# A change to a kernel

A Trainium2 kernel in raw Bass. Each change is traced through the code before it is run; then its result is given, and at the end why.

## The inputs

The reference program's inputs, by name, type and shape:

~~~text
L0_attn_a_x: float32 [4, 2048, 256]
L0_attn_a_Wq: float32 [256, 256]
L0_attn_a_bq: float32 [256]
L0_attn_a_Wk: float32 [256, 256]
L0_attn_a_bk: float32 [256]
L0_attn_a_Wv: float32 [256, 256]
L0_attn_a_bv: float32 [256]
L0_attn_a_Wo: float32 [256, 256]
L0_attn_a_bo: float32 [256]
L0_attn_b_W_KQV: float32 [768, 256]
L0_attn_b_W_O: float32 [256, 256]
L0_ffn_scores: float32 [1024, 8]
L0_ffn_expert_weights: float32 [1024, 2]
L0_ffn_expert_indices: int32 [1024, 2]
L0_ffn_w1: float32 [8, 256, 1024]
L0_ffn_w2: float32 [8, 1024, 256]
L0_ffn_bias: float32 [256]
~~~

## The kernel

This version passes the check below. Parts that the changes do not touch are left out, as marked.

~~~python
from contextlib import ExitStack
import numpy as np
import concourse.bass as bass
from concourse import mybir
F32 = mybir.dt.float32
BF16 = mybir.dt.bfloat16
I32 = mybir.dt.int32
ALU = mybir.AluOpType
ACT = mybir.ActivationFunctionType
AX_X = mybir.AxisListType.X
P = 128
B, L, D = 4, 2048, 256
H, DH = 16, 16
KD = D // P
TT = L // P
QW = 512
NQ = L // QW
E, FF, TOPK = 8, 1024, 2
FT = 1024
NFT = FT // P
NF = FF // P
ET = 2 * P
ETILES = (FT * TOPK + E * (ET - 1)) // ET
assert ETILES % 2
J = NFT * TOPK
ROUTED = 2
EPS = 1e-5
MASKED = -1e30
LOWEST = -3.0e38
SLOTS = 4
GROUP = 4
NPART = 6
Q_PARTS = (0, 0, 0, 1, 1, 2)
K_PARTS = (0, 1, 2, 0, 1, 0)
POS = 12
UNITS = sum(4 * (qt + 1) for qt in range(NQ))
BLOCKS = sum(4 * (qt + 1) for qt in range(NQ))
LOADS = 2 * NPART
CONSTS = 16 * 15
BLOCK = [(qt, kb, max(0, P * (kb - 4 * qt))) for qt in reversed(range(NQ)) for kb in range(4 * qt + 4)]
UNIT = [(qb, kc, QW if kc < qt else P * (qb - 4 * qt + 1))
        for qt in reversed(range(NQ)) for qb in range(4 * qt, 4 * qt + 4) for kc in range(qt + 1)]
HI_UNITS = sum(1 for qb, _, _ in UNIT if qb >= TT // 2)
LO, HI = -1, -2
LO_STEP, HI_STEP = 5, 32
FIRST_LO = next(n for n, x in enumerate(BLOCK) if x[0] == 1)
def stream(with_next):
    return [([n] if with_next else []) + ([LO] if n == LO_STEP else []) +
            ([HI] if with_next and n == HI_STEP else []) for n in range(BLOCKS)]
FIRST_HI = 36
FIRST_STREAM = list(range(FIRST_HI)) + [HI] + list(range(FIRST_HI, UNITS))
ITEMS = UNITS + 2
MBANKS = 3
assert ITEMS % MBANKS == 0
LAST_GROUP = {3: 3, 6: 2, 8: 1, 9: 0}
FIRST_GROUP = {0: 3, 4: 2, 7: 1, 9: 0}
GROUPS = BLOCKS // 4
ROT = 8
PV_LAG = 6
SUM_STEP, TURN_STEP = 5, 7
ACC_STEP = {19: 3, 31: 2, 39: 1}
def steps_of(h):
    return [(0, n) for n in range(ROT, BLOCKS)] + [(1, n) for n in range(ROT)]
def projections():
    seq = [("q", u) for u in range(2 * NQ)] + [("v", t) for t in range(TT // 2)]
    rest = [x for i in range(TT // 2) for x in (("v", TT // 2 + i), ("q", 2 * NQ + i))]
    done = 0
    for i, x in enumerate(rest):
        seq.append(x)
        while done < len(FIRST_STREAM) * (i + 1) // len(rest):
            seq.append(("m", done))
            done += 1
    return seq
PROJECTIONS = projections()
JOBS = [x for x in PROJECTIONS if x[0] != "m"]
def build(nc, x_in, w_a, wo_a, bqk_a, bv_a, bo_a, w_b, wo_b, tri_in, ramp_in, cos_t, sin_t, q_pos, k_pos, ones_rows,
          ident_in, mask_in, sel_in, e_w, e_idx, w1, w2, fbias, out):
    x_a = nc.dram_tensor("x_after_a", (B * L, D), F32, kind="Internal").ap()
    x_raw = nc.dram_tensor("x_before_ffn", (B * FT, D), F32, kind="Internal").ap()
    xs = nc.dram_tensor("rows_by_expert", (ETILES * ET, D), F32, kind="Internal").ap()
    ys = nc.dram_tensor("ffn_by_expert", (ETILES * ET, D), F32, kind="Internal").ap()
    with ExitStack() as ctx:
        def sb(name, shape, dt=F32):
            return ctx.enter_context(nc.sbuf_tensor(name, shape, dt))
        def sem(name):
            return ctx.enter_context(nc.semaphore(name))
        xb = sb("xb", [P, TT, D])
        xn = sb("xn", [P, TT, D])
        xT_f = sb("xT", [P, KD * L])
        parts_f = sb("parts", [P, 12 * L // 2])
        stack_f = sb("stacks", [P, 2 * SLOTS * L // 2])
        v_all = sb("v_all", [P, TT, D])
        v_head = sb("v_head", [P, 2, TT, 2 * DH])
        probs = sb("probs", [P, 8, QW])
        acc_sb = sb("acc_sb", [P, NQ, QW])
        osum = sb("osum", [P, QW])
        wqkv = sb("wqkv", [P, KD, 5 * D])
        wo = sb("wo", [P, KD, D])
        cosb = sb("cosb", [P, L])
        sinb = sb("sinb", [P, L])
        fb_bc = sb("fb_bc", [P, D])
        bqk = sb("bqk", [P, 2, KD])
        identf = sb("identf", [P, P])
        identb = sb("identb", [P, P], BF16)
# ... lines 105 to 114 left out
        rstd = sb("rstd", [P, TT])
        part_max = sb("part_max", [P, TT, NQ])
        negmax = sb("negmax", [P, TT])
        cres = sb("cres", [P, 2, TT // 2])
        cpart = sb("cpart", [P, 2, 3, TT // 2], BF16)
        crow = sb("crow", [3 * TT // 2, 2, P], BF16)
        recip = sb("recip", [P, NQ, 4])
        ewt = sb("ewt", [P, NFT, TOPK])
        eix = sb("eix", [P, NFT, TOPK], I32)
        slot_of = sb("slot_of", [P, J], I32)
        expert_of = sb("expert_of", [P, ETILES], I32)
        bv_bc, bo_bc = wqkv[:, 0, 3 * D:4 * D], wqkv[:, 0, 4 * D:5 * D]
        xT = xT_f[:, :].rearrange("p (k n) -> p k n", k=KD)
        oh = xT_f[:, :].rearrange("p (t d) -> p t d", d=D)
        parts = parts_f[:, :].bitcast(BF16).rearrange("p (a n) -> p a n", n=L)
        stacks = stack_f[:, :].bitcast(BF16).rearrange("p (a n) -> p a n", n=L)
        qf, res, rot1, rot2 = (probs[:, 2 * i:2 * i + 2, :] for i in range(4))
        tri, all_ones = probs[:, 1, 0:P], probs[:, 1, P:2 * P]
        choice = probs[:, 0, 0:J]
        onehot, before, rank = (probs[:, 2 + i, 0:E * J].rearrange("p (e j) -> p e j", e=E) for i in range(3))
        n_of, tiles_of, tiles_to, base_of = (probs[:, 5, i * E:(i + 1) * E] for i in range(4))
        slot_f, expert_f, ramp = (probs[:, 6, i * J:i * J + n] for i, n in enumerate((J, ETILES, ETILES)))
        o_t = acc_sb[:, :, 0:D]
        staged = parts_f[:, 12 * L // 2 - TT * D:].rearrange("p (t d) -> p t d", d=D)
        w1_sb = stack_f[:, 0:2 * KD * FF].rearrange("p (s k f) -> p s k f", s=2, k=KD)
        w2_sb = stack_f[:, 2 * KD * FF:].rearrange("p (s f d) -> p s f d", s=2, f=NF)
        hid = parts_f[:, 0:NF * ET].rearrange("p (f n) -> p f n", f=NF)
        xs_sb, xsT, ys_sb = (parts_f[:, NF * ET + i * 4 * D:NF * ET + (i + 1) * 4 * D]
                             .rearrange("p (s c n) -> p s c n", s=2, c=2) for i in range(3))
        picked = v_all
        def part(proj, half, i):
            return parts[:, (half * 2 + proj) * 3 + i, :]
        def q_stack(s):
            return stacks[:, 2 * s, :]
        def k_stack(s):
            return stacks[:, 2 * s + 1, :]
        ps_s = ctx.enter_context(nc.psum_tensor("ps_s", [P, 3, QW], F32))
        ps_m = ctx.enter_context(nc.psum_tensor("ps_m", [P, MBANKS, QW], F32))
        ps_acc = ctx.enter_context(nc.psum_tensor("ps_acc", [P, QW], F32))
        ps_o = ctx.enter_context(nc.psum_tensor("ps_o", [P, QW], F32))
        c_ps = [ps_m[:, i, 0:P // 2].bitcast(BF16) for i in range(MBANKS)]
        def ring(i):
            return (ps_s[:, 0, :], ps_s[:, 1, :], ps_s[:, 2, :], ps_acc[:, :])[i % 4]
        y_bank = (ps_m[:, 2, 0:D], ps_o[:, 0:D])
        def s_bank(j, n):
            return (n + j) % 3, (1, 4, 4)[n] if j == 0 and n < 3 else 3
        passed = sem("passed")
        consts_in = sem("consts_in")
        weights_in = sem("weights_in")
        xb_in = sem("xb_in")
        xn_in = sem("xn_in")
        x_stored = sem("x_stored")
        ones_in = sem("ones_in")
        q_scaled = sem("q_scaled")
        stack_in = [sem(f"stack_in{s}") for s in range(SLOTS)]
        rows_in = [[sem(f"rows_in{g}{s}") for s in range(SLOTS)] for g in range(2)]
        dve_step = sem("dve_step")
        pool_step = sem("pool_step")
        var_ready = sem("var_ready")
        sd_ready = sem("sd_ready")
        rstd_out = sem("rstd_out")
        xn_ready = sem("xn_ready")
        xn_turned = sem("xn_turned")
        xT_ready = sem("xT_ready")
        v_mm = sem("v_mm")
        v_ready = sem("v_ready")
        qk_mm = sem("qk_mm")
        rotated = sem("rotated")
        roped = sem("roped")
# ... lines 184 to 200 left out
        o_norm = sem("o_norm")
        stack_free = sem("stack_free")
        ot_mm = sem("ot_mm")
        ot_out = sem("ot_out")
# ... lines 205 to 211 left out
        table_ready = sem("table_ready")
        xs_zeroed = sem("xs_zeroed")
        xs_scattered = sem("xs_scattered")
        xs_in = [sem("xs_in0"), sem("xs_in1")]
# ... lines 216 to 226 left out
        c_row = (POS + 16 * NPART, 16 * NPART)
        assert H == TT == 4 * NQ
        def upto(per, ly, b16, n, more=0):
            return b16 * per + (per * (ly * B * H + n) + more)
        def item_count(ly, hb, h, at):
            if h is None:
                return upto(ITEMS, ly, hb, 0, at)
            return upto(ITEMS, ly, hb, h, len(FIRST_STREAM) + at)
        def turned(ly, b16, n):
            return b16 + (ly * B * TT + n)
        def item_at(more, n):
            return sum(len(x) for x in stream(more)[:n])
        def freed(ly, b16, kind, i):
            return ((res_out, rotated)[ly] if kind == "q" else v_ready,
                    b16 + (i + 1 if ly and kind == "q" else ly * B * TT + i + 1))
        block = ctx.enter_context(nc.Block())
        @block.sync
        def _(sp):
            for dst, src in ((identf[:, :], ident_in[0]), (identb[:, :], ident_in[1]), (mask[:, :], mask_in[0]), (early[:, :], mask_in[1]),
                             (sel[:, :], sel_in), (bv_bc, bv_a), (bo_bc, bo_a), (fb_bc[:, :], fbias),
                             (bqk[:, :, :], bqk_a), (tri, tri_in), (ramp, ramp_in), (cosb[:, :], cos_t), (sinb[:, :], sin_t),
                             (ewt[:, :, :], e_w.rearrange("(t p) k -> p t k", p=P)),
                             (eix[:, :, :], e_idx.rearrange("(t p) k -> p t k", p=P))):
                sp.dma_start(dst, src).then_inc(consts_in, 16)
            def weights(ly):
                w, w_o = ((w_a, wo_a), (w_b, wo_b))[ly]
                n = w.shape[1]
                sp.dma_start(wqkv[:, :, 0:n], w.rearrange("(k p) n -> p k n", p=P)).then_inc(weights_in, 16)
                sp.dma_start(wo[:, :, :], w_o.rearrange("(k p) n -> p k n", p=P)).then_inc(weights_in, 16)
                for s in range(SLOTS):
                    sp.dma_start(k_stack(s)[c_row[ly]:c_row[ly] + 3, :], ones_rows).then_inc(ones_in, 16)
            def load_stack(ly, b16, h):
                s = h % SLOTS
                half, r = h // 8, 16 * (h % 8)
                sp.wait_ge(stack_free, upto(1, ly, b16, h, 1))
                sp.sem_inc(passed, 1)
                if h % 8 == 0:
                    sp.wait_ge(qk_split, upto(1, ly, b16, 8 * half + 8))
                for stack, source, proj in ((q_stack(s), Q_PARTS, 0), (k_stack(s), K_PARTS, 1)):
                    for g, i in enumerate(source):
                        to = prod_row[ly] + 16 * g
                        sp.dma_start(stack[to:to + 16, :], part(proj, half, i)[r:r + 16, :]).then_inc(stack_in[s], 16)
                if ly == 0:
                    sp.dma_start(q_stack(s)[0:POS, :], q_pos[h]).then_inc(stack_in[s], 16)
                    sp.dma_start(k_stack(s)[0:POS, :], k_pos[h]).then_inc(stack_in[s], 16)
            def load_rows(ly, b16, h, g):
                s = h % SLOTS
                first = (TT // 2 * P, 0)[g]
                if g:
                    before = item_count(ly, b16, h, LO_STEP + 1 if h + 1 < H else 0)
                elif h == 0:
                    before = item_count(ly, b16, None, FIRST_HI)
                else:
                    before = item_count(ly, b16, h - 1, HI_STEP + 2)
                sp.wait_ge(item_used, before + 1)
                for i in range(3):
                    row = q_stack(s)[c_row[ly] + i:c_row[ly] + i + 1, first:first + TT // 2 * P]
                    sp.dma_start(row, crow[TT // 2 * i:TT // 2 * (i + 1), g, :]).then_inc(rows_in[g][s], 16)
            def rows_of(x, b, n=TT):
                return x.rearrange("(b t p) d -> p b t d", p=P, t=n)[:, bass.ds(b, 1), :, :]\
                    .rearrange("p o t d -> p (o t) d")
            sp.wait_ge(pool_step, 3)
            for i in range(2):
                rows = slice(i * (ETILES * ET // 2), (i + 1) * (ETILES * ET // 2))
                sp.dma_start(xs[rows, :].rearrange("(p t) d -> p (t d)", p=P), xT_f[:, 0:ETILES * ET // 2 // P * D])\
                    .then_inc(xs_zeroed, 16)
            def expert_weights(i, s):
                e = sp.value_load(expert_of[0:1, bass.ds(i, 1)], min_val=0, max_val=E - 1)
                sp.dma_start(w1_sb[:, s, :, :], w1[bass.ds(e, 1), :, :]
                             .rearrange("o (k p) f -> p (o k) f", p=P)).then_inc(ew_in[s], 16)
                sp.dma_start(w2_sb[:, s, :, :], w2[bass.ds(e, 1), :, :]
                             .rearrange("o (f p) d -> p (o f) d", p=P)).then_inc(ew_in[s], 16)
            def slots(x, i):
                return x.rearrange("(i c p) d -> p i c d", p=P, c=2)[:, bass.ds(i, 1), :, :]\
                    .rearrange("p o c d -> p (o c) d")
            def store_ys(ly, i, s):
                sp.wait_ge(ys_out, 2 * i + (ly * 2 * ETILES + 3))
                sp.sem_inc(passed, 1)
                sp.dma_start(slots(ys, i), ys_sb[:, s, :, :]).then_inc(ys_stored[s], 16)
            stored = 32 * B + 16
            def batch(ly, b, last):
                b16 = b * TT
                x_from = (x_in, x_a)[ly]
                for h in range(3):
                    load_stack(ly, b16, h)
                load_rows(ly, b16, 0, 0)
                load_rows(ly, b16, 0, 1)
                sp.wait_ge(x_stored, b * 32 + (ly * stored + 1))
                sp.sem_inc(passed, 1)
                sp.dma_start(xb[:, :, :], rows_of(x_from, b)).then_inc(xb_in, 16)
                sp.wait_ge(xn_turned, turned(ly, b16, TT))
                sp.sem_inc(passed, 1)
                if last:
                    sp.dma_start(xn[:, 0:NFT, :], rows_of(x_raw, ROUTED, NFT)).then_inc(xn_in, 16)
                else:
                    sp.dma_start(xn[:, :, :], rows_of(x_from, b + 1)).then_inc(xn_in, 16)
                for h in range(H):
                    if h + 3 < H:
                        load_stack(ly, b16, h + 3)
                    if h + 1 < H:
                        load_rows(ly, b16, h + 1, 0)
                        load_rows(ly, b16, h + 1, 1)
                if last:
                    sp.wait_ge(stack_free, upto(1, ly, b16, H, SLOTS))
                    sp.wait_ge(table_ready, 2)
                    expert_weights(0, 0)
                    expert_weights(1, 1)
                sp.wait_ge((x_ready, y_added)[ly], upto(1, ly, b16, TT))
                sp.sem_inc(passed, 1)
                sp.dma_start(rows_of(x_raw, b, NFT), xb[:, 0:NFT, :]).then_inc(x_stored, 16)
                sp.wait_ge(x_staged, upto(1, ly, b16, TT))
                sp.sem_inc(passed, 1)
                sp.dma_start(rows_of((x_a, out)[ly], b), staged).then_inc(x_stored, 16)
            for ly in range(2):
                weights(ly)
                if ly == 0:
                    sp.dma_start(xn[:, :, :], rows_of(x_in, 0)).then_inc(xn_in, 16)
                with sp.Fori(0, B - 1) as b:
                    batch(ly, b, False)
                batch(ly, B - 1, True)
                for s in range(2):
                    if s == 0:
                        sp.wait_ge(xs_scattered, (ly + 1) * 16 * J)
                    sp.dma_start(xs_sb[:, s, :, :], slots(xs, s)).then_inc(xs_in[s], 16)
                sp.wait_ge(x_stored, ly * stored + 32 * B + 1)
                sp.dma_start(xb[:, 0:NFT, :], rows_of(x_raw, ROUTED, NFT)).then_inc(xb_in, 16)
                if ly == 0:
                    sp.dma_start(xn[:, :, :], rows_of(x_a, 0)).then_inc(xn_in, 16)
                def next_tile(i, s):
                    sp.wait_ge(fy_mm, 2 * i + (ly * 2 * ETILES - 2))
                    sp.sem_inc(passed, 1)
                    sp.dma_start(xs_sb[:, s, :, :], slots(xs, i)).then_inc(xs_in[s], 16)
                    expert_weights(i, s)
                    store_ys(ly, i - 2, s)
                with sp.Fori(1, ETILES // 2) as ip:
                    for s in range(2):
                        next_tile(2 * ip + s, s)
                next_tile(ETILES - 1, 0)
                store_ys(ly, ETILES - 2, 1)
                store_ys(ly, ETILES - 1, 0)
                sp.wait_ge(ffn_out, (ly + 1) * NFT)
                to = (x_a, out)[ly][ROUTED * L:ROUTED * L + FT, :].rearrange("(t p) d -> p t d", p=P)
                sp.dma_start(to, xb[:, 0:NFT, :]).then_inc(x_stored, 16)
                sp.wait_ge(x_stored, (ly + 1) * stored + 1)
        @block.gpsimd
        def _(pool):
            pool.memset(v_head[:, :, :, :], 1.0).then_inc(pool_step, 1)
            pool.memset(zeros[:, :], 0.0).then_inc(pool_step, 1)
            pool.memset(xT_f[:, :], 0.0).then_inc(pool_step, 1)
            pool.wait_ge(pool_step, 3)
            steps = 3
            per_group = 3
            def copy_v_head(slot, h):
                pool.sem_inc(passed, 1)
                pool.tensor_copy(v_head[:, slot, :, 0:DH], v_all[:, :, bass.ds(DH * h, DH)])\
                    .then_inc(v_head_ready, 1)
            def split_max(ly, hb, h, g):
                cols = (slice(TT // 2, TT), slice(0, TT // 2))[g]
                pool.wait_ge(m_ready, upto(2, ly, hb, h, g + 1))
                pool.sem_inc(passed, 1)
                pool.tensor_copy(cpart[:, g, 0, :], negmax[:, cols]).then_inc(pool_step, 1)
                pool.wait_ge(pool_step, upto(2 * per_group, ly, hb, h, steps + g * per_group + 1))
                pool.tensor_tensor(cres[:, g, :], negmax[:, cols], cpart[:, g, 0, :], ALU.subtract)\
                    .then_inc(pool_step, 1)
                pool.wait_ge(pool_step, upto(2 * per_group, ly, hb, h, steps + g * per_group + 2))
                pool.sem_inc(passed, 1)
                pool.tensor_copy(cpart[:, g, 1, :], cres[:, g, :]).then_inc(pool_step, 1)
                pool.wait_ge(pool_step, upto(2 * per_group, ly, hb, h, steps + g * per_group + 3))
                pool.tensor_tensor(cpart[:, g, 2, :], cres[:, g, :], cpart[:, g, 1, :], ALU.subtract)\
                    .then_inc(c_ready, 1)
            def head(ly, hb, h, slot, col_head):
                split_max(ly, hb, h, 0)
                split_max(ly, hb, h, 1)
                copy_v_head(slot, col_head)
            def batch(ly, b, last):
                b16 = b * TT
                for u in range(4 * NQ):
                    if ly:
                        pool.wait_ge(rotated, b16 + (u + 1))
                        if u >= 2:
                            pool.wait_ge(res_out, upto(1, ly, b16, u - 1))
                        pool.tensor_tensor(qf[:, u % 2, :], rot1[:, u % 2, :], rot2[:, u % 2, :], ALU.add)\
                            .then_inc(roped, 1)
                    else:
                        half, proj, n = u // 8, u // 4 % 2, u % 4
                        p2, p3 = (part(proj, half, i)[:, n * QW:(n + 1) * QW] for i in (1, 2))
                        pool.wait_ge(part2_out, upto(1, ly, b16, u + 1))
                        pool.tensor_tensor(p3, res[:, u % 2, :], p2, ALU.subtract).then_inc(qk_split, 1)
                    if u == 13:
                        split_max(ly, b16, 0, 0)
                pool.wait_ge(v_ready, upto(1, ly, b16, TT))
                copy_v_head(0, 0)
                split_max(ly, b16, 0, 1)
                with pool.Fori(0, (H - 2) // 2) as i:
                    hb = b16 + 2 * i
                    for j in range(2):
                        head(ly, hb, j + 1, (j + 1) % 2, 2 * i + j + 1)
                head(ly, b16, H - 1, (H - 1) % 2, H - 1)
                if last:
                    pool.wait_ge(table_ready, 2)
                    pool.wait_ge(xs_zeroed, 32)
                    pool.wait_ge(xn_ready, (ly + 1) * (B + 1) * TT)
                    for j in range(J):
                        pool.indirect_dma_start(xs[:, :], bass.IndirectOffsetOnAxis(ap=slot_of[:, j:j + 1], axis=0),
                                                xn[:, j // TOPK, :], None).then_inc(xs_scattered, 16)
                for t in range(TT):
                    pool.wait_ge((x_ready, y_added)[ly], upto(1, ly, b16, t + 1))
                    pool.tensor_tensor(staged[:, t, :], xb[:, t, :], fb_bc[:, :], ALU.add).then_inc(x_staged, 1)
            for ly in range(2):
# ... lines 436 to 440 left out
                for j in range(J):
                    j = j % NFT * TOPK + j // NFT
                    pool.indirect_dma_start(picked[:, j, :], None, ys[:, :],
                                            bass.IndirectOffsetOnAxis(ap=slot_of[:, j:j + 1], axis=0))\
                        .then_inc(picked_in[j % TOPK], 16)
        @block.scalar
        def _(act):
            def turn_out(ly, b16, n):
                for t in range(n):
                    act.wait_ge(xn_turned, turned(ly, b16, t + 1))
                    act.activation(xT[:, :, t * P:(t + 1) * P],
                                   ps_m[:, t % MBANKS, 0:D].rearrange("p (k n) -> p k n", k=KD), ACT.Copy)\
                        .then_inc(xT_ready, 1)
            def std(norm):
                act.wait_ge(var_ready, norm + 1)
                act.activation(sd[:, :], vpe[:, :], ACT.Sqrt).then_inc(sd_ready, 1)
            def acc_evac(ly, hb, h, qt):
                act.wait_ge(pv_mm, upto(GROUPS, ly, hb, h, {3: 4, 2: 7, 1: 9, 0: 10}[qt]))
                if qt == NQ - 1:
                    act.wait_ge(sum_mm, upto(1, ly, hb, h, 1))
                act.activation(acc_sb[:, qt, :], ps_acc[:, :], ACT.Copy).then_inc(acc_out, 1)
            def exp_block(ly, hb, h, j, n, opening):
                qt, kb, q0 = BLOCK[n]
                act.wait_ge(s_mm, upto(BLOCKS, ly, hb, h, n + 1))
                if not opening:
                    act.wait_ge(pv_mm, upto(GROUPS, ly, hb, h, n // 4 - 1))
                act.activation(probs[:, n % 8, 0:QW - q0], ps_s[:, s_bank(j, n)[0], q0:QW], ACT.Exp)\
                    .then_inc(exp_done, 1)
            def head(ly, hb, h, j, more, after):
                for dh, n in steps_of(h):
                    if not dh or more:
                        exp_block(ly, hb, h + dh, (j + dh) % GROUP, n, False)
                    if not dh and n in ACC_STEP:
                        acc_evac(ly, hb, h, ACC_STEP[n])
                    if not more and not dh and n == 28:
                        std(after)
                    if dh and n == 3:
                        acc_evac(ly, hb, h, 0)
                    if dh and n == SUM_STEP + 1:
                        act.wait_ge(sum_mm, upto(1, ly, hb, h, 2))
                        act.activation(osum[:, :], ps_o[:, :], ACT.Copy).then_inc(sum_out, 1)
            def place(u, i):
                half, proj, n = u // 8, u // 4 % 2, u % 4
                return part(proj, half, i)[:, n * QW:(n + 1) * QW]
            def part1(ly, b16, u):
                half, proj = u // 8, u // 4 % 2
                if u == 2 * NQ:
                    act.wait_ge(x_stored, b16 * 2 + (ly * (32 * B + 16) + 1))
                if ly == 0:
                    act.wait_ge(qk_mm, upto(1, ly, b16, u + 1))
                    act.activation(place(u, 0), ring(JOBS.index(("q", u))), ACT.Identity,
                                   bias=bqk[:, proj, half:half + 1]).then_inc(part1_out, 1)
                else:
                    act.wait_ge(roped, b16 + (u + 1))
                    act.activation(place(u, 0), qf[:, u % 2, :], ACT.Copy).then_inc(part1_out, 1)
            def part2(ly, b16, u):
                act.wait_ge(res_out, upto(1, ly, b16, u + 1))
                act.activation(place(u, 1), res[:, u % 2, :], ACT.Copy).then_inc(part2_out, 1)
            act.wait_ge(consts_in, CONSTS)
            act.activation(bqk[:, 0, :], bqk[:, 0, :], ACT.Copy, scale=DH ** -0.5).then_inc(q_scaled, 1)
            for ly in range(2):
                act.wait_ge(weights_in, 32 * (ly + 1))
# ... lines 503 to 509 left out
                with act.Fori(0, B) as b:
                    b16 = b * TT
                    turn_out(ly, b16, TT)
                    for kind, i in PROJECTIONS:
                        if kind == "v" and ly:
                            act.wait_ge(v_mm, upto(1, ly, b16, i + 1))
                            act.activation(v_all[:, i, :], ring(2 * JOBS.index((kind, i)))[:, 0:D], ACT.Copy)\
                                .then_inc(v_ready, 1)
                        if kind == "q":
                            if i % (2 * NQ) >= ly:
                                part1(ly, b16, i - ly)
                            if i % (2 * NQ) >= ly + 1:
                                part2(ly, b16, i - ly - 1)
                            if i % (2 * NQ) == 2 * NQ - 1:
                                for k in range(i - ly + 1, i + 1):
                                    part2(ly, b16, k - 1)
                                    part1(ly, b16, k)
                                part2(ly, b16, i)
                    act.wait_ge(qk_split, upto(1, ly, b16, TT))
                    for n in range(ROT):
                        exp_block(ly, b16, 0, 0, n, True)
                    with act.Fori(0, H // GROUP - 1) as i:
# ... lines 532 to 544 left out
                def turn_slots(i, s):
                    act.wait_ge(xs_turned, i + (ly * ETILES + 1))
                    act.activation(xsT[:, s, :, :], ps_m[:, s, :].rearrange("p (k n) -> p k n", k=KD), ACT.Copy)\
                        .then_inc(xsT_ready, 1)
                def hidden(i, s, more):
                    for f in range(NF):
                        act.wait_ge(h_mm, i * NF + (ly * ETILES * NF + f + 1))
                        act.activation(hid[:, f, :], ring(f)[:, 0:ET], ACT.Gelu).then_inc(gelu_out, 1)
                    if more:
                        turn_slots(i + 1, 1 - s)
# ... lines 555 to 560 left out
        def _(pe):
            pe.wait_ge(consts_in, CONSTS)
            pe.wait_ge(pool_step, 2)
            pe.sem_inc(stack_free, SLOTS)
            for done in (acc_out, sum_mm, o_norm, x_stored, ys_out):
# ... lines 566 to 573 left out
            def turn_xn(ly, b16, n):
                for t in range(n):
                    pe.wait_ge(xn_ready, b16 + (ly * (B + 1) * TT + t + 1))
                    if t >= MBANKS:
                        pe.wait_ge(xT_ready, turned(ly, b16, t - MBANKS + 1))
                    for k in range(KD):
                        mm = pe.transpose(ps_m[:, t % MBANKS, k * P:(k + 1) * P], xn[:, t, k * P:(k + 1) * P],
                                          identf[:, :])
                    mm.then_inc(xn_turned, 1)
# ... lines 583 to 604 left out
            def item(ly, hb, h, at, what, slot):
# ... lines 606 to 621 left out
                pe.matmul(ps_m[:, bank, 0:w], q_stack(slot)[0:rows, qb * P:(qb + 1) * P],
                          k_stack(slot)[0:rows, kc * QW:kc * QW + w], start=True, stop=True).then_inc(item_mm, 1)
            def stack_count(ly, hb, h, slot):
                per_a, per_b = 16 * (LOADS + 2), 16 * LOADS
                per = (per_a, per_b)[ly]
                before = per_a * B * (H // SLOTS) if ly else 0
                return hb * (per // SLOTS) + (before + per // SLOTS * (h - slot) + per)
            def rows_count(ly, hb, h, slot):
                per = 16 * 3
                return hb * (per // SLOTS) + per // SLOTS * (ly * B * H + h - slot + SLOTS)
            def scores(ly, hb, h, n, slot, opening):
                qt, kb, q0 = BLOCK[n]
                rows = c_row[ly] + 3
# ... lines 635 to 647 left out
            def times_v(ly, hb, h, g, slot):
                fresh = g in FIRST_GROUP
                if fresh:
                    pe.wait_ge(acc_out, upto(NQ, ly, hb, h, NQ - FIRST_GROUP[g]))
                if g == GROUPS - 1:
                    pe.matmul(ps_acc[:, :], zeros[0:P // 2, :], q_stack(slot)[0:P // 2, 0:QW], start=True, stop=False,
                              skip_group_check=True).then_inc(stack_free, 1)
                    fresh = False
                pe.wait_ge(exp_done, upto(BLOCKS, ly, hb, h, 4 * g + 4))
# ... lines 657 to 669 left out
            def sum_up(ly, hb, h):
                pe.wait_ge(acc_out, upto(NQ, ly, hb, h, NQ + 1))
                pe.wait_ge(o_norm, upto(1, ly, hb, h, 1))
                for qt in range(NQ):
                    mm = pe.matmul(ps_o[32 * qt:32 * qt + 32, :], sel[:, :], acc_sb[:, qt, :], start=True, stop=True)
                mm.then_inc(sum_mm, 1)
            def turn_sum(ly, hb, h):
                pe.wait_ge(sum_out, upto(1, ly, hb, h, 1))
                for c in range(4):
                    mm = pe.transpose(ps_o[:, c * P:(c + 1) * P], osum[:, c * P:(c + 1) * P], identf[:, :])
                mm.then_inc(o_mm, 1)
            def one_block(ly, hb, h, n, slot, more, opening):
                scores(ly, hb, h, n, slot, opening)
                at = item_at(more, n)
                for what in stream(more)[n]:
                    item(ly, hb, h, at, what, (slot + 1) % SLOTS)
                    at += 1
                if n >= PV_LAG and (n - PV_LAG) % 4 == 0:
                    times_v(ly, hb, h, (n - PV_LAG) // 4, slot)
# ... lines 689 to 701 left out
            for ly in range(2):
                pe.wait_ge(weights_in, 32 * (ly + 1))
                pe.wait_ge(q_scaled, (2, 4)[ly])
                pe.wait_ge(ones_in, 16 * SLOTS * (ly + 1))
                with pe.Fori(0, B) as b:
                    b16 = b * TT
# ... lines 708 to 715 left out
                    pe.wait_ge(v_ready, upto(1, ly, b16, TT))
                    pe.wait_ge(*freed(ly, b16, "q", 4 * NQ - 1))
                    for n in range(ROT):
                        one_block(ly, b16, 0, n, 0, True, True)
# ... lines 720 to 744 left out
                def turn_slots(i, s):
                    pe.wait_ge(xs_in[s], (i - s) * 8 + (ly * 16 * ((ETILES + 1 - s) // 2) + 16))
                    for k in range(KD):
                        for c in range(2):
                            mm = pe.transpose(ps_m[:, s, k * ET + c * P:k * ET + (c + 1) * P],
                                              xs_sb[:, s, c, k * P:(k + 1) * P], identf[:, :])
                    mm.then_inc(xs_turned, 1)
# ... lines 752 to 778 left out
        def _(dve):
            dve.memset(part_max[:, :, :], LOWEST).then_inc(dve_step, 1)
            dve.wait_ge(consts_in, CONSTS)
            count = 1
            def done(ins):
                nonlocal count
                ins.then_inc(dve_step, 1)
                count += 1
                dve.wait_ge(dve_step, count)
# ... lines 788 to 818 left out
            done(dve.tensor_scalar(expert_f, expert_f, float(E - 1), 1.0, ALU.min, ALU.mult))
            dve.tensor_copy(expert_of[:, :], expert_f).then_inc(table_ready, 1)
            dve.wait_ge(table_ready, 2)
            setup_steps = count
            ln_steps = 6
            def norm(nth):
                def base(k):
                    return nth * ln_steps + (setup_steps + k)
                dve.wait_ge(xn_in, nth * 16 + 16)
                for t in range(TT):
                    mm = dve.bn_stats(stats[:, t, :], xn[:, t, :])
                mm.then_inc(dve_step, 1)
                dve.wait_ge(dve_step, base(1))
                dve.sem_inc(passed, 1)
                for t in range(TT):
                    mm = dve.bn_aggr(mv[:, t, :], stats[:, t, :])
                mm.then_inc(dve_step, 1)
                dve.wait_ge(dve_step, base(2))
                dve.tensor_scalar_add(vpe[:, :], mv[:, :, 1], EPS).then_inc(var_ready, 1)
                dve.wait_ge(sd_ready, nth + 1)
                dve.reciprocal(r0[:, :], sd[:, :]).then_inc(dve_step, 1)
                dve.wait_ge(dve_step, base(3))
                dve.tensor_tensor(r1[:, :], r0[:, :], r0[:, :], ALU.mult).then_inc(dve_step, 1)
                dve.wait_ge(dve_step, base(4))
                dve.tensor_tensor(r1[:, :], r1[:, :], vpe[:, :], ALU.mult).then_inc(dve_step, 1)
                dve.wait_ge(dve_step, base(5))
                dve.tensor_scalar(r1[:, :], r1[:, :], -0.5, 1.5, ALU.mult, ALU.add).then_inc(dve_step, 1)
                dve.wait_ge(dve_step, base(6))
                dve.tensor_tensor(rstd[:, :], r0[:, :], r1[:, :], ALU.mult).then_inc(rstd_out, 1)
                dve.wait_ge(rstd_out, nth + 1)
                for t in range(TT):
                    dve.tensor_scalar(xn[:, t, :], xn[:, t, :], mv[:, t, 0:1], rstd[:, t:t + 1],
                                      ALU.subtract, ALU.mult).then_inc(xn_ready, 1)
            def use_item(ly, hb, h, at, what):
                before = item_count(ly, hb, h, at)
                bank = (len(FIRST_STREAM) * (h is not None) + at) % MBANKS
                dve.wait_ge(item_mm, before + 1)
                if what in (LO, HI):
                    g = (1, 0)[what == HI]
                    dve.tensor_copy(crow[:, g, :], c_ps[bank][0:3 * TT // 2, :]).then_inc(item_used, 1)
                    return
                qb, kc, w = UNIT[what]
                if kc == qb // 4:
                    dve.sem_inc(passed, 1)
                    dve.tensor_tensor_reduce(ps_m[:, bank, 0:w], ps_m[:, bank, 0:w], mask[:, QW - w:QW], 1.0, LOWEST,
                                             ALU.add, ALU.max, part_max[:, qb, kc:kc + 1]).then_inc(item_used, 1)
                else:
                    dve.reduce_max(part_max[:, qb, kc:kc + 1], ps_m[:, bank, 0:w], AX_X).then_inc(item_used, 1)
                if what + 1 in (HI_UNITS, UNITS):
                    g = (HI_UNITS, UNITS).index(what + 1)
                    cols = (slice(TT // 2, TT), slice(0, TT // 2))[g]
                    dve.wait_ge(item_used, before + 1)
                    dve.tensor_reduce(negmax[:, cols], part_max[:, cols, :], AX_X, ALU.max, negate=True)\
                        .then_inc(m_ready, 1)
            def beside(ly, hb, h, more, n):
                at = item_at(more, n)
                for what in stream(more)[n]:
                    use_item(ly, hb, h, at, what)
                    at += 1
            def normalise(ly, hb, h, col):
                o = ps_o[:, :].rearrange("p (c q d) -> p q c d", c=4, q=NQ)
                dve.wait_ge(o_mm, upto(1, ly, hb, h, 1))
                dve.reciprocal(recip[:, :, :], o[:, :, :, DH]).then_inc(recip_out, 1)
                dve.wait_ge(recip_out, upto(1, ly, hb, h, 1))
                dve.tensor_tensor(oh[:, :, bass.ds(col, DH)].rearrange("p (q c) d -> p q c d", c=4), o[:, :, :, 0:DH],
                                  recip[:, :, :].rearrange("p q (c o) -> p q c o", o=1).broadcast_to([P, NQ, 4, DH]),
                                  ALU.mult).then_inc(o_norm, 1)
            def head(ly, hb, h, more, more2, col, nth):
                if not more:
                    for n in range(ROT, BLOCKS):
                        beside(ly, hb, h, more, n)
                    norm(nth)
                for dh, n in steps_of(h):
                    if dh and more:
                        beside(ly, hb, h + 1, more2, n)
                    if not dh and more:
                        beside(ly, hb, h, more, n)
                normalise(ly, hb, h, col)
            def rotate(b16, u):
                n = u % 4
                cols = slice(n * QW, (n + 1) * QW)
                job = JOBS.index(("q", u))
                dve.wait_ge(qk_mm, upto(1, 1, b16, u + 1))
                if u >= 2:
                    dve.wait_ge(roped, b16 + (u - 1))
                dve.tensor_tensor(rot1[:, u % 2, :], ring(2 * job), cosb[:, cols], ALU.mult)
                dve.tensor_tensor(rot2[:, u % 2, :], ring(2 * job + 1), sinb[:, cols], ALU.mult).then_inc(rotated, 1)
            def place(u, i):
                half, proj, n = u // 8, u // 4 % 2, u % 4
                return part(proj, half, i)[:, n * QW:(n + 1) * QW]
            def rest(ly, b16, u):
                half, proj = u // 8, u // 4 % 2
                dve.wait_ge(part1_out, upto(1, ly, b16, u + 1))
                if u >= 2:
                    dve.wait_ge(qk_split, upto(1, ly, b16, u - 1))
                if ly == 0:
                    dve.scalar_tensor_tensor(out=res[:, u % 2, :], in0=ring(JOBS.index(("q", u))),
                                             scalar=bqk[:, proj, half:half + 1], in1=place(u, 0),
                                             op0=ALU.add, op1=ALU.subtract).then_inc(res_out, 1)
                else:
                    dve.tensor_tensor(res[:, u % 2, :], qf[:, u % 2, :], place(u, 0), ALU.subtract)\
                        .then_inc(res_out, 1)
            def part3(b16, u):
                dve.wait_ge(part2_out, upto(1, 1, b16, u + 1))
                dve.tensor_tensor(place(u, 2), res[:, u % 2, :], place(u, 1), ALU.subtract).then_inc(qk_split, 1)
            norm(0)
            for ly in range(2):
                with dve.Fori(0, B) as b:
                    b16 = b * TT
                    for kind, i in PROJECTIONS:
                        if kind == "m":
                            use_item(ly, b16, None, i, FIRST_STREAM[i])
                        elif kind == "v" and ly == 0:
                            dve.wait_ge(v_mm, upto(1, ly, b16, i + 1))
                            dve.tensor_tensor(v_all[:, i, :], ring(JOBS.index((kind, i)))[:, 0:D], bv_bc, ALU.add)\
                                .then_inc(v_ready, 1)
                        elif kind == "q" and ly == 0:
                            rest(ly, b16, i)
                        elif kind == "q":
                            rotate(b16, i)
                            if i % 8 >= 1:
                                rest(ly, b16, i - 1)
                            if i % 8 >= 2:
                                part3(b16, i - 2)
                            if i % 8 == 7:
                                part3(b16, i - 1)
                                rest(ly, b16, i)
                                part3(b16, i)
                    for n in range(ROT):
                        beside(ly, b16, 0, True, n)
                    with dve.Fori(0, H // GROUP - 1) as i:
# ... lines 950 to 969 left out
                def ys_tile(i, s):
                    for c in range(2):
                        dve.wait_ge(fy_mm, 2 * i + (ly * 2 * ETILES + c + 1))
                        if c == 0:
                            dve.wait_ge(ys_stored[s], (i - s) * 8 + (ly * 16 * ((ETILES + 1 - s) // 2) + 16))
                        dve.tensor_copy(ys_sb[:, s, c, :], y_bank[c]).then_inc(ys_out, 1)
# ... lines 976 to 986 left out
def kernel(**inputs):
# ... lines 988 to 998 left out
    bqk = np.stack([g["L0_attn_a_bq"].reshape(KD, P).T, g["L0_attn_a_bk"].reshape(KD, P).T], axis=1)
# ... lines 1000 to 1003 left out
    cos_t = np.cos(freqs).astype(np.float32)[:, feat // 2].T
    sin_t = (np.sin(freqs).astype(np.float32)[:, feat // 2] * np.where(feat % 2, 1, -1)).T.astype(np.float32)
    slopes = np.power(np.float32(2.0), (np.float32(-8.0) * np.arange(1, H + 1, dtype=np.float32) / np.float32(H)))
    slopes = slopes.astype(np.float32)
    cut, rest = [], slopes.copy()
# ... lines 1009 to 1011 left out
        rest = (rest - cut[-1]).astype(np.float32)
# ... lines 1013 to 1026 left out
    for q in range(4):
        for d in range(DH + 1):
            sel[2 * DH * q + d, d] = 1.0
    def rows(v):
        return np.ascontiguousarray(np.broadcast_to(v[None, :], (P, D)))
    arrays = {
# ... lines 1033 to 1043 left out
    for name, a in arrays.items():
        a = np.ascontiguousarray(a)
        maps[name + "_dram"] = a
        aps[name] = nc.dram_tensor(name + "_dram", a.shape, mybir.dt.from_np(a.dtype), kind="ExternalInput").ap()
    aps["ident_in"] = (aps.pop("ident_f"), aps.pop("ident_b"))
    aps["mask_in"] = (aps.pop("late_keys"), aps.pop("early_queries"))
    aps["out"] = nc.dram_tensor("out_dram", (B * L, D), F32, kind="ExternalOutput").ap()
# ... lines 1051 to 1054 left out
~~~

## The check

Each version is built for the chip and then run in the instruction-level simulator with its race detector on. The run must end, and the outputs must be finite and agree with the reference within bounds. A version can fail by a data race, a semaphore race, a deadlock, NaN or inf, wrong values, a read of memory that it has not written, or a refusal by the build. The simulator fills memory that was never written with NaN and refuses most reads of bytes that still belong to an earlier tile. The race detector takes semaphore waits and drains, with what follows from them, as order. Queue order serves between TensorE's matmuls and transposes, except in the row-tile case below; on another engine it does not order a compute instruction's write after an earlier compute instruction's read, whatever the distance. It also counts as data races, when nothing orders them, two engines on one PSUM bank and 32-partition quadrant, reads included; two matmuls from different row tiles of one tiling mode into one bank and quadrant; and two Pool instructions in which different Q7 cores both read or both write the same 16 partitions, the cores being counted from each operand's start partition. A wait on an engine's compute instruction covers its earlier compute instructions. Most reads of SBUF or PSUM bytes last written under another tensor's name are refused, padding included.

## Change 1, to the kernel above

~~~diff
--- before.py
+++ after.py
@@ -36,7 +36,7 @@
 UNITS = sum(4 * (qt + 1) for qt in range(NQ))
 BLOCKS = sum(4 * (qt + 1) for qt in range(NQ))
 LOADS = 2 * NPART
-CONSTS = 16 * 15
+CONSTS = 16 * 13
 BLOCK = [(qt, kb, max(0, P * (kb - 4 * qt))) for qt in reversed(range(NQ)) for kb in range(4 * qt + 4)]
 UNIT = [(qb, kc, QW if kc < qt else P * (qb - 4 * qt + 1))
         for qt in reversed(range(NQ)) for qb in range(4 * qt, 4 * qt + 4) for kc in range(qt + 1)]
@@ -55,15 +55,17 @@
 LAST_GROUP = {3: 3, 6: 2, 8: 1, 9: 0}
 FIRST_GROUP = {0: 3, 4: 2, 7: 1, 9: 0}
 GROUPS = BLOCKS // 4
-ROT = 8
+ROT = 9
 PV_LAG = 6
-SUM_STEP, TURN_STEP = 5, 7
+SUM_STEP, TURN_STEP = 6, 8
 ACC_STEP = {19: 3, 31: 2, 39: 1}
 def steps_of(h):
     return [(0, n) for n in range(ROT, BLOCKS)] + [(1, n) for n in range(ROT)]
 def projections():
-    seq = [("q", u) for u in range(2 * NQ)] + [("v", t) for t in range(TT // 2)]
-    rest = [x for i in range(TT // 2) for x in (("v", TT // 2 + i), ("q", 2 * NQ + i))]
+    early_v = 10
+    seq = [("q", u) for u in range(2 * NQ)] + [("v", t) for t in range(early_v)] + [("q", 2 * NQ)]
+    rest = [("q", 2 * NQ + 1 + i // 2) if i % 2 else ("v", early_v + i // 2) for i in range(2 * (TT - early_v))]
+    rest.append(("q", 4 * NQ - 1))
     done = 0
     for i, x in enumerate(rest):
         seq.append(x)
@@ -165,6 +167,7 @@
         xn_in = sem("xn_in")
         x_stored = sem("x_stored")
         ones_in = sem("ones_in")
+        rope_in = sem("rope_in")
         q_scaled = sem("q_scaled")
         stack_in = [sem(f"stack_in{s}") for s in range(SLOTS)]
         rows_in = [[sem(f"rows_in{g}{s}") for s in range(SLOTS)] for g in range(2)]
@@ -244,17 +247,22 @@
         def _(sp):
             for dst, src in ((identf[:, :], ident_in[0]), (identb[:, :], ident_in[1]), (mask[:, :], mask_in[0]), (early[:, :], mask_in[1]),
                              (sel[:, :], sel_in), (bv_bc, bv_a), (bo_bc, bo_a), (fb_bc[:, :], fbias),
-                             (bqk[:, :, :], bqk_a), (tri, tri_in), (ramp, ramp_in), (cosb[:, :], cos_t), (sinb[:, :], sin_t),
+                             (bqk[:, :, :], bqk_a), (tri, tri_in), (ramp, ramp_in),
                              (ewt[:, :, :], e_w.rearrange("(t p) k -> p t k", p=P)),
                              (eix[:, :, :], e_idx.rearrange("(t p) k -> p t k", p=P))):
                 sp.dma_start(dst, src).then_inc(consts_in, 16)
+            sp.dma_start(xn[:, :, :], x_in.rearrange("(b t p) d -> p b t d", p=P, t=TT)[:, 0, :, :]).then_inc(xn_in, 16)
             def weights(ly):
                 w, w_o = ((w_a, wo_a), (w_b, wo_b))[ly]
                 n = w.shape[1]
                 sp.dma_start(wqkv[:, :, 0:n], w.rearrange("(k p) n -> p k n", p=P)).then_inc(weights_in, 16)
                 sp.dma_start(wo[:, :, :], w_o.rearrange("(k p) n -> p k n", p=P)).then_inc(weights_in, 16)
+            def ones_rows_of_k(ly):
                 for s in range(SLOTS):
                     sp.dma_start(k_stack(s)[c_row[ly]:c_row[ly] + 3, :], ones_rows).then_inc(ones_in, 16)
+            weights(0)
+            for dst, src in ((cosb[:, :], cos_t), (sinb[:, :], sin_t)):
+                sp.dma_start(dst, src).then_inc(rope_in, 16)
             def load_stack(ly, b16, h):
                 s = h % SLOTS
                 half, r = h // 8, 16 * (h % 8)
@@ -290,11 +298,13 @@
                 rows = slice(i * (ETILES * ET // 2), (i + 1) * (ETILES * ET // 2))
                 sp.dma_start(xs[rows, :].rearrange("(p t) d -> p (t d)", p=P), xT_f[:, 0:ETILES * ET // 2 // P * D])\
                     .then_inc(xs_zeroed, 16)
-            def expert_weights(i, s):
-                e = sp.value_load(expert_of[0:1, bass.ds(i, 1)], min_val=0, max_val=E - 1)
-                sp.dma_start(w1_sb[:, s, :, :], w1[bass.ds(e, 1), :, :]
+            def expert(i):
+                return sp.value_load(expert_of[0:1, bass.ds(i, 1)], min_val=0, max_val=E - 1)
+            def expert_w1(i, s):
+                sp.dma_start(w1_sb[:, s, :, :], w1[bass.ds(expert(i), 1), :, :]
                              .rearrange("o (k p) f -> p (o k) f", p=P)).then_inc(ew_in[s], 16)
-                sp.dma_start(w2_sb[:, s, :, :], w2[bass.ds(e, 1), :, :]
+            def expert_w2(i, s):
+                sp.dma_start(w2_sb[:, s, :, :], w2[bass.ds(expert(i), 1), :, :]
                              .rearrange("o (f p) d -> p (o f) d", p=P)).then_inc(ew_in[s], 16)
             def slots(x, i):
                 return x.rearrange("(i c p) d -> p i c d", p=P, c=2)[:, bass.ds(i, 1), :, :]\
@@ -327,10 +337,10 @@
                         load_rows(ly, b16, h + 1, 0)
                         load_rows(ly, b16, h + 1, 1)
                 if last:
-                    sp.wait_ge(stack_free, upto(1, ly, b16, H, SLOTS))
                     sp.wait_ge(table_ready, 2)
-                    expert_weights(0, 0)
-                    expert_weights(1, 1)
+                    for k in range(SLOTS):
+                        sp.wait_ge(stack_free, upto(1, ly, b16, H - SLOTS + k + 1, SLOTS))
+                        (expert_w1, expert_w2)[k // 2](k % 2, k % 2)
                 sp.wait_ge((x_ready, y_added)[ly], upto(1, ly, b16, TT))
                 sp.sem_inc(passed, 1)
                 sp.dma_start(rows_of(x_raw, b, NFT), xb[:, 0:NFT, :]).then_inc(x_stored, 16)
@@ -338,9 +348,7 @@
                 sp.sem_inc(passed, 1)
                 sp.dma_start(rows_of((x_a, out)[ly], b), staged).then_inc(x_stored, 16)
             for ly in range(2):
-                weights(ly)
-                if ly == 0:
-                    sp.dma_start(xn[:, :, :], rows_of(x_in, 0)).then_inc(xn_in, 16)
+                ones_rows_of_k(ly)
                 with sp.Fori(0, B - 1) as b:
                     batch(ly, b, False)
                 batch(ly, B - 1, True)
@@ -352,11 +360,13 @@
                 sp.dma_start(xb[:, 0:NFT, :], rows_of(x_raw, ROUTED, NFT)).then_inc(xb_in, 16)
                 if ly == 0:
                     sp.dma_start(xn[:, :, :], rows_of(x_a, 0)).then_inc(xn_in, 16)
+                    weights(1)
                 def next_tile(i, s):
                     sp.wait_ge(fy_mm, 2 * i + (ly * 2 * ETILES - 2))
                     sp.sem_inc(passed, 1)
                     sp.dma_start(xs_sb[:, s, :, :], slots(xs, i)).then_inc(xs_in[s], 16)
-                    expert_weights(i, s)
+                    expert_w1(i, s)
+                    expert_w2(i, s)
                     store_ys(ly, i - 2, s)
                 with sp.Fori(1, ETILES // 2) as ip:
                     for s in range(2):
@@ -367,7 +377,7 @@
                 sp.wait_ge(ffn_out, (ly + 1) * NFT)
                 to = (x_a, out)[ly][ROUTED * L:ROUTED * L + FT, :].rearrange("(t p) d -> p t d", p=P)
                 sp.dma_start(to, xb[:, 0:NFT, :]).then_inc(x_stored, 16)
-                sp.wait_ge(x_stored, (ly + 1) * stored + 1)
+            sp.wait_ge(x_stored, 2 * stored + 1)
         @block.gpsimd
         def _(pool):
             pool.memset(v_head[:, :, :, :], 1.0).then_inc(pool_step, 1)
@@ -462,7 +472,7 @@
             def exp_block(ly, hb, h, j, n, opening):
                 qt, kb, q0 = BLOCK[n]
                 act.wait_ge(s_mm, upto(BLOCKS, ly, hb, h, n + 1))
-                if not opening:
+                if not opening or n >= 8:
                     act.wait_ge(pv_mm, upto(GROUPS, ly, hb, h, n // 4 - 1))
                 act.activation(probs[:, n % 8, 0:QW - q0], ps_s[:, s_bank(j, n)[0], q0:QW], ACT.Exp)\
                     .then_inc(exp_done, 1)
@@ -923,6 +933,8 @@
                 dve.tensor_tensor(place(u, 2), res[:, u % 2, :], place(u, 1), ALU.subtract).then_inc(qk_split, 1)
             norm(0)
             for ly in range(2):
+                if ly:
+                    dve.wait_ge(rope_in, 32)
                 with dve.Fori(0, B) as b:
                     b16 = b * TT
                     for kind, i in PROJECTIONS:
~~~

### Trace

1. Hunks in order.
 - `CONSTS` goes from 16*15 to 16*13.
 - `ROT` 8 to 9 and `SUM_STEP, TURN_STEP` 5,7 to 6,8. These touch probs slots, ps_s, ps_o, osum.
 - `projections()` reordered: JOBS, ring banks, positions of the "m" items.
 - New semaphore `rope_in`; cosb and sinb loads move to it.
 - The first xn load and `weights(0)` move ahead of the zeroing DMAs; `ones_rows_of_k(ly)` split off.
 - `expert_weights` split into `expert_w1` and `expert_w2`, one `value_load` each.
 - The last batch loads w1/w2 after four staged `stack_free` waits.
 - `weights(1)` moves into the FFN tail of layer 0.
 - The `x_stored` wait at the end of each layer becomes one wait after both.
 - `exp_block` waits on pv_mm when `n >= 8`, opening included.
 - DVE waits `rope_in` 32 before layer 1.

2. Constants. The old list has identf, identb, mask, early, sel, bv, bo, fb, bqk, tri, ramp, cosb, sinb, ewt, eix: 15. Without the rope pair it is 13, and 16*13 = 208 is all of them. Does anyone read cosb or sinb without the new wait? The printed reader is `rotate`, called on DVE only with ly = 1, after `dve.wait_ge(rope_in, 32)`. Two DMAs give 32, so the full count is required.

3. First xn load. `x_in.rearrange(...)[:, 0, :, :]` is [P, TT, D], the shape of xn. `norm(0)` waits `xn_in` 16. `weights(0)` writes columns 0:n while `bv_bc`, `bo_bc` sit in columns 3D:5D of k = 0; layer A carries q, k, v, so the columns are disjoint provided w_a is 3D wide (its construction is left out). `ones_rows_of_k(0)` still adds 4*16 = 64, matching `16 * SLOTS * (ly + 1)`.

4. New job order, by hand. q0-7 are jobs 0-7, v0-9 jobs 8-17, q8 job 18. Then `rest`: v10,q9,v11,q10,v12,q11,v13,q12,v14,q13,v15,q14, plus q15. That is 13 entries, jobs 19-31; all 16 v and 16 q appear once, each kind ascending, so the counts in `v_ready`, `res_out`, `qk_mm` keep their meaning. FIRST_STREAM has 41 entries, and at i = 12, 41*13//13 = 41, so all are placed.

5. Can Pool deadlock at `if u == 13: split_max(ly, b16, 0, 0)`? It waits for the first m_ready, written after unit HI_UNITS-1; HI_UNITS = 16 + 12 = 28. After rest index 8 (v14) 41*9//13 = 28 units are placed, ahead of q13 at index 9. So PE and DVE finish unit 27 before q13, and the wait can be met.
 HI sits at stream index 36. After index 11 (q14), 41*12//13 = 37 items are placed, so HI follows q14. Layer 0: HI needs c_ready, so Pool u = 13 needs part2(13), which ACT does at i = 14 after part1(14); q14 is already projected and DVE's `rest(13)` came at q13. Layer 1: Pool u = 13 needs `rotated` 14, from DVE at q13, and `res_out` 12, from `rest(11)` at q12. No cycle.

6. Adjacent q14, q15. Layer 1 banks: job 30 uses ring 0,1 and job 31 ring 2,3; v15 is job 29, ring 2. DVE `rest(15)` waits `qk_split` 14; in layer 0 Pool increments that for u = 13 before its `split_max`, and in layer 1 DVE's own part3(13) precedes `rest(15)`. The reuse waits are in the left-out `project`; `freed` counts by kind and index, which still ascend. At the end `v_ready` TT and `freed` of q15 cover the last four banks before opening scores.

7. q8 now precedes every item, and part1 at u == 8 waits `x_stored` 32b + base. Those stores belong to the previous batch, which SP issues before this batch's loads, so SP depends on nothing here to get there.

8. ROT = 9. Opening runs n = 0..8. Block 8 writes `probs[:, 0]`, which PE reads as block 0 in group 0. `if not opening or n >= 8` makes ACT wait for 8//4-1 = 1 group. PE issues `times_v` group 0 at n = 6, needing exp_done 4, so n = 8 can proceed. The aliases qf and res in probs are finished by ACT's `qk_split` TT wait. Steady steps are (0, 9..39), (1, 0..8): 40 in all. The middle evacuations at 19, 31, 39 stay in the first part, LO at 5 in the second, HI at 32 in the first, so item order is unchanged.

9. Sum and turn. ACT evacuates qt 0 at (1,3), PE `sum_up` belongs to step 6, ACT copies osum after exp 7 (`SUM_STEP + 1`), PE turns at 8, still below ROT. Exp 7 needs score 7, issued before step 8, and only groups of earlier heads. DVE's `normalise` comes after items of (1,8). The placement inside PE's `head` is left out, but either side of `one_block(8)` satisfies these waits.

10. Staged expert loads. Slot s of stack_f covers floats 2048s to 2048s+2047. w1_sb s = 0,1 is slots 0,1 (KD*FF = 2048); w2_sb s = 0,1 is slots 2,3 (NF*D = 2048). k = 0..3 picks w1(0), w1(1), w2(0), w2(1). The wait is H-4+k+1+4 = 17+k; PE starts the semaphore at 4, so 17 means 13 heads, index 12, slot 0, freed; k = 3 gives 20, head 15, slot 3. That is the count `load_stack` would use for head 16+k. The increment sits on `pe.matmul(... q_stack(slot)[0:P // 2 ...]`, after all scores of that head, so earlier PE reads are covered. Per `ew_in[s]` the order remains w1 then w2. `expert_of` is covered by `table_ready` 2. The second `value_load` is legal on the same bytes; register use doubles, though nothing printed bounds it.

11. `weights(1)` early: who may still read wqkv or wo? SP has waited `x_ready` for all TT tiles of batch B-1; those follow the last output projection, so earlier PE and DVE reads are behind it, and bv_bc too. Where bo_bc is added is left out; x_ready is the finished row. `weights_in` 64 cannot be met earlier, as only 32 exist before.

12. Removed gate: ACT and PE used `weights_in` 64 as proof that the FFN had ended. Now it can arrive mid-FFN. Does anything slip? PE also waits `ones_in` 128, whose last four DMAs are issued after SP's `ffn_out` wait. ACT's `turn_out` waits xn_turned from PE; DVE's `rotate` waits qk_mm; Pool waits `rotated`. So parts, v_all/picked and xT stay behind the gate. ACT's left-out lines after its wait precede this; `q_scaled` suggests scaling of loaded weights.
 `ones_rows_of_k(1)` overwrites stack_f: SP's `store_ys` wait for the last tile follows fy_mm, hence all PE reads of w1 and w2.

13. Removed `x_stored` wait after layer 0. Batch 0 of layer 1 waits `ly * stored + 1` = stored+1 before loading xb, the same value; no x_stored increment is issued between. x_a rows of batch 2 go to xn only later. `load_stack` in layer 1 waits qk_split 72 first, behind PE. The end keeps 2*stored+1.

14. Weighing: no fault is established. The riskiest new access is exp of opening block 8 into `probs[:, 0]`, closed by `if not opening or n >= 8`; next is the lost weights gate, closed by `pe.wait_ge(ones_in, 16 * SLOTS * (ly + 1))`. Residual risk lies in left-out `project`, `head` and ACT lines. The forecast is that the version passes.

Verdict before the run: it passes the check (chance of passing: 80 in 100).

### Result

The version failed with a data race.

~~~text
RaceCondition: Single-core race (core 0)
WRITE(xT) without proper synchronization with prior op READ(xT) that updates xs_zeroed to 32, but this WRITE only waited on xs_zeroed >= 0. The prior op is SDMA packets on HWDGE queue of SP (qSPDynamicHW) engines 0,1,2,3,4,5,6,7,8,9,10,11,12,13,14,15 (#19 on engine 0).
Prior Instruction I-72 :  SP DMACopy out=[dt.float32@rows_by_expert_set+491520:[[3840, 128], [1, 3840]]] in=[dt.float32@xT_set:[[4096, 128], [1, 3840]]] queue=qSPDynamicHW mode=Copy oob_is_err=True cce_op=AluOpType.bypass single_packet=False ant_dge_precooked=True  update:S[xs_zeroed]+=16
Current Instruction I-3630 : ACT Activation wait:S[xn_turned]>=R[Activation_tmp_3627] out=[dt.float32@xT_set:[[4096, 128], [2048, 2], [1, 128]]] in=[dt.float32@ps_m_set:[[1536, 128], [1, 256]], 0, 1, 0] func=ActivationFunctionType.Copy  update:S[xT_ready]++1
~~~

## Trying a fix

The message sets I-3630, an ACT copy in `turn_out` that writes xT, against I-72, the second zeroing DMA. That DMA reads `xT_f` and brings `xs_zeroed` to 32, while ACT has waited for 0. Before the change, SP issued batch 0's `xn` load after the zeroing DMAs on the same queue, so within each ring its writes followed their reads. Then `xn_in`, `xn_ready` and `xn_turned` carried that order to ACT. Change 1 moves the `xn` load above `sp.wait_ge(pool_step, 3)`, so this chain no longer covers the zeroing. It no longer covers Pool's memset of `xT_f` either. Before its first xT write, ACT must wait for the full 32 of both DMAs. One wait ahead of the layer loop supplies this, covers the memset through SP's wait, and keeps the early load.

~~~diff
--- before.py
+++ after.py
@@ -509,4 +509,5 @@
             act.wait_ge(consts_in, CONSTS)
             act.activation(bqk[:, 0, :], bqk[:, 0, :], ACT.Copy, scale=DH ** -0.5).then_inc(q_scaled, 1)
+            act.wait_ge(xs_zeroed, 32)
             for ly in range(2):
                 act.wait_ge(weights_in, 32 * (ly + 1))
~~~

Both DMAs add 16 to `xs_zeroed`, so 32 is the full count and every read of xT has ended before ACT writes it. Later writers of xT, such as `normalise`, follow ACT through `o_mm`. SP reaches the zeroing after Pool's three memsets, none of which needs ACT, so no deadlock arises. The remaining risk is a second fault hidden by the first, in the left-out projection waits or the moved `weights(1)`. Chance of passing: 83 in 100.

The patched version passed the check.

The run confirms the wait on `xs_zeroed`; the patched version was not run on a chip. It cures the race and gives up ACT's start ahead of the zeroing. The same wait ahead of PE's layer loop would likely also do. The cause overlooks `weights(0)`, also moved. The `xn` chain no longer covers the memset, but `pe.wait_ge(ones_in, 16 * SLOTS * (ly + 1))` likely still does, through SP's `pool_step` 3; the call of `turn_xn` that it must precede is left out.

## Why change 1 failed

By the Trainium skill's DMA page, a semaphore increment lands after that SDMA engine's earlier writes; within a ring, a later write follows an earlier read. `weights_in`, like the activations' load, carried this cover. `ones_rows` cannot: with 3 destination partitions it uses at most 3 engines.

On a chip the order is missing too. Corrupted bytes would be finite values in `xs`; Pool waits `xs_zeroed` 32 before scattering the real rows, so likely only padding rows suffer, which `picked` does not appear to fetch. Harm to the output is not run.

The trace in hindsight. Step 3 is where the fault was missed. For the `xn` load and `weights(0)` it checked shape, the wait of `norm(0)`, columns and the `ones_in` count of 64. It never asked which earlier DMAs a wait on those loads had covered.

Printed code showed it. Before the patch, the printed wait on `xs_zeroed` is Pool's, under `if last:`, and `xT` shares `xT_f` with the zeroing source. `act.wait_ge(weights_in, 32 * (ly + 1))`, PE's wait on the same count and `dve.wait_ge(xn_in, nth * 16 + 16)` were the printed gates before `turn_out` whose loads reached all 16 engines after the zeroing; `ones_in` remains, on 3 partitions.

Step 12 applied this kind of question to layer 1 and found its gate, but never to layer 0's start. Step 14's forecast of a pass was false, and the `ones_in` wait that it names closes the gate of layer 1 only. Its choice of `probs[:, 0]` as the riskiest access was therefore misplaced, and so was its residual risk in left-out lines, since the fault lay in printed ones. The counts in steps 4, 5 and 10 recount correctly.

To carry over. When a DMA is moved ahead of others on an HWDGE queue, list the earlier DMAs that waits on its semaphore used to cover, and check that each of their reads is still ordered before the next write of its buffer. A later DMA that runs on fewer engines than the earlier one does not replace that cover on the engines that it does not use.
